# A change to a kernel

A Trainium2 kernel in raw Bass. Each change is traced through the code before it is run; then its result is given, and at the end why.

## The inputs

From the reference program:

~~~python
kernel_name = 'mk_cond_seq_d1_seqx_r2_8215a7'
~~~

The reference program's inputs, by name, type and shape:

~~~text
x: float32 [4, 1024, 512]
cond_1024: float32 [4, 512]
L0_cond_g1: float32 [1]
L0_cond_g2: float32 [1]
L0_cond_gq: float32 [1]
L0_cond_gk: float32 [1]
L0_cond_Wqkv: float32 [1536, 512]
L0_cond_bqkv: float32 [1536]
L0_cond_Wproj: float32 [512, 512]
L0_cond_bproj: float32 [512]
L0_cond_Wfc1: float32 [2048, 512]
L0_cond_bfc1: float32 [2048]
L0_cond_Wfc2: float32 [512, 2048]
L0_cond_bfc2: float32 [512]
L0_cond_Wada: float32 [3072, 512]
L0_cond_bada: float32 [3072]
~~~

## The kernel

This version passes the check below. Parts that the changes do not touch are left out, as marked.

~~~python
from contextlib import ExitStack
import concourse.bass as bass
from concourse import mybir
F32 = mybir.dt.float32
F32R = mybir.dt.float32r
ALU = mybir.AluOpType
ACT = mybir.ActivationFunctionType
P = 128
B, T, D = 4, 1024, 512
H, DH = 16, 32
FF = 4 * D
KT = D // P
HG = P // DH
NG = H // HG
CH = 512
NH = T // CH
NT = T // P
CT = CH // P
NC = B * NH
STEPS = NH * NT
BSTEPS = NG * STEPS
ADDS = NT - 1
NM = FF // P
RING = 3
EPS2 = 1e-24
# ... lines 26 to 28 left out
NA_NOW = 2 * D // CH
NA_LATER = 6 * D // CH - NA_NOW
# ... lines 31 to 34 left out
AFTER = B * BSTEPS
def v_of(t, steps):
    return "v", 0, t, steps
def k_of(g, half, steps):
    return "k", g, half, steps
def q_of(g, half, steps):
    return "q", g, half, steps
def placed(step, b, products):
    plan = []
    for kind, g, x, steps in products:
        plan.append((step, steps, b, kind, g, x))
        step += steps
    return plan
def first_half(v_steps, steps):
# ... lines 49 to 60 stand in the diff
                       k_of(1, 1, 3), v_of(6, 2), q_of(1, 1, 3), k_of(2, 1, 2), v_of(7, 2), q_of(2, 1, 3), k_of(3, 1, 3), q_of(3, 1, 3)])
for b in range(2, B):
    PLAN += placed(BSTEPS * b - 48, b, first_half(2, 3) + SECOND_HALF)
FILL = {step + i: (p, kind, b, g, x, i, steps) for p, (step, steps, b, kind, g, x) in enumerate(PLAN) for i in range(steps)}
UNIT = [(b, g, kind, x) for _, _, b, kind, g, x in PLAN if kind != "v"]
UNIT_END = [step + steps - 1 for step, steps, _, kind, _, _ in PLAN if kind != "v"]
VTILE = [(b, x) for _, _, b, kind, _, x in PLAN if kind == "v"]
VOUT = {step + steps: n for n, (step, steps) in enumerate((s, c) for s, c, _, kind, _, _ in PLAN if kind == "v")}
NUMBER = [sum(1 for q in PLAN[:p] if (q[3] == "v") == (PLAN[p][3] == "v")) for p in range(len(PLAN))]
ROWS, COMPACT, INVERT, INVERTED, SPREAD, OUT = 1, 2, 5, 5, 6, 8
# ... lines 71 to 91 stand in the diff
    step += 2
    while step in SUM_AT or step in ROWS_AT or step in TURN_AT and step >= 0:
        step += 1
    SUM_AT[step] = n
INV_AT, FIN_AT = ({step + after: n for step, n in SUM_AT.items()} for after in (1, 2))
STACK_LOAD = {}
for step, n in FIN_AT.items():
# ... lines 99 to 101 left out
    STACK_LOAD.setdefault(max(step + 1, at), []).append(n)
TAIL = max(FIN_AT) + 1
PRODUCT_OF_UNIT = [p for p, x in enumerate(PLAN) if x[3] != "v"]
# ... lines 105 to 114 stand in the diff
    return max(units) + 1, VTILE.index((b, t)) + 1
def full(ap):
# ... lines 117 to 124 stand in the diff
    gain_in = [sem(f"gain_in{n}") for n in range(4)]
# ... lines 126 to 131 stand in the diff
        def load_gain(n):
            g = ("g1", "g2", "gq", "gk")[n]
            sp.dma_start(gains[:, n:n + 1], dram[g].rearrange("(a n) -> a n", a=1).broadcast_to([P, 1])).then_inc(gain_in[n], 16)
# ... lines 135 to 145 stand in the diff
            load_gain(n)
    def gpsimd(pool):
        ident, bones = small["ident"], small["head_ones"]
        pool.memset(ident[:], 0.0).then_inc(zeroed, 1)
# ... lines 150 to 160 left out
            pool.memset(bones[r, r], 1.0).then_inc(masks, 1)
        pool.wait_ge(masks, 5 + HG)
# ... lines 163 to 176 stand in the diff
    def scalar_ready(act):
# ... lines 178 to 191 stand in the diff
        nc.vector.tensor_scalar(ce[:], ce[:], 1.0, None, ALU.add).then_inc(sig_c, 1)
        dve.wait_ge(sig_c, 1)
        nc.vector.reciprocal(cs[:], ce[:]).then_inc(sig_c, 1)
        dve.wait_ge(sig_c, 2)
        nc.vector.tensor_tensor(silu, cT[:], cs[:], ALU.mult).then_inc(silu_c, 1)
    def vector_x_gain(dve):
# ... lines 198 to 200 left out
    def vector_gains(dve):
# ... lines 202 to 214 left out
    def vector_split(dve, n):
        dve.wait_ge(high, n + 1)
        nc.vector.tensor_tensor(wq_lo[:, :, columns[n]], wstage[n][:], full(wq_hi[:, :, columns[n]]), ALU.subtract).then_inc(low, 1)
    def vector_mod(dve):
# ... lines 219 to 221 left out
        for b in range(B):
            nc.vector.tensor_tensor(mod[:, b, :], made[:, b, :], bada[:], ALU.add).then_inc(mod_ready, 1)
        dve.wait_ge(mod_ready, B)
# ... lines 225 to 232 stand in the diff
    xt, unused, h_full, v_bias, qk_bias, mod, scale1 = (mem[x] for x in ("xt", "unused", "h_full", "v_bias", "qk_bias", "mod", "scale1"))
    x_sq, x_sqc, x_inv, wq_hi, wq_lo = (mem[x] for x in ("x_sq", "x_sqc", "x_inv", "wq_hi", "wq_lo"))
    scores, pv, gemm, aux = (psum[x] for x in ("scores", "pv", "gemm", "aux"))
    ada_w = [t[:] for t in probs] + [sums[:]]
    ada_rows = [slice(i * DH, i * DH + B) for i in range(NA_LATER)]
# ... lines 238 to 243 stand in the diff
    v_mm, v_moved = sem("v_mm"), sem("v_moved")
    unit_mm, raw_done, sq_done = sem("unit_mm"), sem("raw_done"), sem("sq_done")
    ss_mm, ln_done, norm_done = sem("ss_mm"), sem("ln_done"), sem("norm_done")
    normed, part_hi, part_lo, parts_stored = sem("normed"), sem("part_hi"), sem("part_lo"), sem("parts_stored")
    k_in = [[sem(f"k_in{s}_{h}") for h in range(NH)] for s in range(2)]
    q_in = [sem(f"q_in{h}") for h in range(NH)]
    qk_mm, exp_done, pv_mm = sem("qk_mm"), sem("exp_done"), sem("pv_mm")
    added = sem("added")
    rs_mm, rows_moved, o_done, o_stored = sem("rs_mm"), sem("rows_moved"), sem("o_done"), sem("o_stored")
    rows_stored, compact_in, inverted = sem("rows_stored"), sem("compact_in"), sem("inverted")
    inverse_stored, inverse_in = sem("inverse_stored"), sem("inverse_in")
    ada_w_in = [sem(f"ada_w_in{i}") for i in range(NA_LATER)]
    ada_bias_in, ada_mm, ada_made, ada_stored = sem("ada_bias_in"), sem("ada_mm_later"), sem("ada_made"), sem("ada_stored_later")
    def bank_of_turn(n):
# ... lines 258 to 263 stand in the diff
        mlp_step, mlp_last = mlp["sync"](sp)
        def load_x(n):
            if n >= XS:
                sp.wait_ge(turned, n - XS + 1)
# ... lines 268 to 310 left out
        for L in range(START, AFTER + 1):
# ... lines 312 to 333 left out
        last = NC * NG - 1
# ... lines 335 to 340 left out
    def tensor(pe):
        mlp_last = mlp["tensor"](pe)
        issued = dict(squares=0, turns=0, rows=0)
        def qk(L, p):
# ... lines 345 to 351 left out
                    pe.wait_ge(q_in[half], 64 * (group + 1))
# ... lines 353 to 359 stand in the diff
                                      start=True, stop=True)
            mm.then_inc(qk_mm, 1)
# ... lines 362 to 367 stand in the diff
                pe.wait_ge(o_done, hh - NH + 1)
            for h in range(HG):
                mm = nc.tensor.matmul(pv[hh % NH][h * DH:(h + 1) * DH, :], v[b % 2][:, j, (g * HG + h) * DH:(g * HG + h + 1) * DH],
                                      probs[l % RING][:, h, :], start=(j == 0), stop=(j == NT - 1))
            mm.then_inc(pv_mm, 1)
# ... lines 373 to 380 stand in the diff
            pe.wait_ge(added, ADDS * (hh + 1))
            aux_free()
            for h in range(HG):
                mm = nc.tensor.matmul(aux[h * DH:(h + 1) * DH, :], small["ones"][:], sums[:, h, :], start=True, stop=True)
            mm.then_inc(rs_mm, 1)
            issued["rows"] += 1
        def sum_squares(n):
            pe.wait_ge(sq_done, n + 1)
            aux_free()
            nc.tensor.matmul(aux[:], small["head_ones"][:], squares[:], start=True, stop=True).then_inc(ss_mm, 1)
            issued["squares"] += 1
        def turn(n):
            pe.wait_ge(x_normed, n + 1)
# ... lines 394 to 400 stand in the diff
            mm.then_inc(turned, 1)
            issued["turns"] += 1
# ... lines 403 to 408 left out
        def unit_products(p, which, b, g, half, lo, hi):
            at = (0 if which == "q" else D) + g * P
            c = slice(half * CH, (half + 1) * CH)
            terms = [(w, h, k) for k in range(KT) for w, h in ((wq_hi, h_hi), (wq_hi, h_lo), (wq_lo, h_hi))]
# ... lines 413 to 418 stand in the diff
            if hi == len(terms):
                mm.then_inc(unit_mm, 1)
        def v_products(p, b, t, lo, hi):
            c = slice(t * P, (t + 1) * P)
            terms = [(h, w, k) for k in range(KT) for h, w in ((h_hi, wq_hi), (h_hi, wq_lo), (h_lo, wq_hi))]
# ... lines 424 to 429 stand in the diff
            if hi == len(terms):
                mm.then_inc(v_mm, 1)
# ... lines 432 to 443 left out
        for L in range(START, AFTER):
            if L >= 0:
                qk(L, 0)
# ... lines 447 to 465 stand in the diff
                        if k == 0:
                            pe.wait_ge(ada_w_in[i], 16)
                        mm = nc.tensor.matmul(pv[1][r, :], silu[:, k, :], ada_w[i][:, k, :], start=(k == 0), stop=(k == KT - 1))
                mm.then_inc(ada_mm, 1)
        weigh(AFTER - 1)
        mlp_last(lambda: row_sums(NC * NG - 1))
    def scalar(act):
# ... lines 473 to 478 left out
        def inverse_root(n):
            act.wait_ge(ln_done, n + 1)
            nc.scalar.activation(norms[:], norms[:], ACT.Exp, scale=-0.5, bias=small["ln_bias"][:]).then_inc(norm_done, 1)
        def square(n):
            act.wait_ge(raw_done, n + 1)
# ... lines 484 to 492 stand in the diff
                act.wait_ge(v_mm, v_tiles)
            nc.scalar.activation(h_hi[:, :, t * P:(t + 1) * P], buffer_of_turn(n)[:], ACT.Copy).then_inc(hi_done, 1)
        def exponentials(L, p):
# ... lines 496 to 500 left out
            nc.scalar.activation(probs[L % RING][:, 2 * p:2 * p + 2, :], scores[p][:], ACT.Exp,
                                 bias=small["shift"][:]).then_inc(exp_done, 1)
        def move_rows(hh):
# ... lines 504 to 506 left out
            else:
                act.wait_ge(ada_made, NA_LATER)
# ... lines 509 to 517 stand in the diff
                    act.dma_start(inverse[ada_rows[i], :], dram["bada"][cols].rearrange("(a n) -> a n", a=1).broadcast_to([B, CH])).then_inc(ada_bias_in, 16)
            if L == 0:
                setup["scalar_ready"](act)
# ... lines 521 to 527 stand in the diff
                exponentials(L, 1)
            if L in ROWS_AT:
                move_rows(ROWS_AT[L])
# ... lines 531 to 539 left out
        def split_h(n):
            c = slice(n % NT * P, (n % NT + 1) * P)
            pool.wait_ge(hi_done, n + 1)
            nc.gpsimd.tensor_tensor(h_lo[:, :, c], buffer_of_turn(n)[:], full(h_hi[:, :, c]), ALU.subtract).then_inc(lo_done, 1)
        def inverse_root(n):
            t = n % NT
            pool.wait_ge(stat_clamped, n + 1)
            nc.gpsimd.tensor_tensor(x_inv[:, t:t + 1], x_sqc[:, t:t + 1], small["minus_half"][:, 0:1], ALU.pow).then_inc(inv_done, 1)
        for L in range(START, AFTER):
# ... lines 549 to 577 left out
        def invert(hh):
            dve.wait_ge(compact_in, 16 * (hh + 1))
            nc.vector.reciprocal(compact[:], compact[:]).then_inc(inverted, 1)
# ... lines 581 to 606 left out
        def normalise(n):
            t = n % NT
            dve.wait_ge(inv_done, n + 1)
            nc.vector.tensor_scalar(xt[n % XS][:], xt[n % XS][:], x_inv[:, t:t + 1], small["x_gain"][:],
                                    ALU.mult, ALU.mult).then_inc(x_normed, 1)
# ... lines 612 to 635 left out
        for L in range(START, AFTER):
# ... lines 637 to 674 left out
        last = NC * NG - 1
        mlp_last(lambda: invert(last), lambda: output(last))
    return dict(sync=sync, tensor=tensor, scalar=scalar, gpsimd=gpsimd, vector=vector)
def build_mlp(nc, sem, small, dram, mem, psum):
    wp, w1, w2, z, act_full, act_parts = (mem[x] for x in ("wp", "w1", "w2", "z", "act_full", "act_parts"))
    wp_raw, w1_raw, w2_raw = mem["wp_raw"], mem["w1_raw"], mem["w2_raw"]
    heads, heads_parts, x_tile, y_norm, z_full = (mem[x] for x in ("heads", "heads_parts", "x_tile", "y_norm", "z_full"))
    y, y_next, result, gate1, gate2 = (mem[x] for x in ("y", "y_next", "result", "gate1", "gate2"))
    p_bias, f2_bias, f1_bias, gated_bias = (mem[x] for x in ("p_bias", "f2_bias", "f1_bias", "gated_bias"))
    mod, scale1, y_sq, y_sqc, y_inv = (mem[x] for x in ("mod_mlp", "scale1_mlp", "y_sq", "y_sqc", "y_inv"))
    heads_first = [y[:, t, :].rearrange("p (k n) -> p k n", k=KT) for t in range(CT)]
    gated = result[0][:]
    scores, pv = psum["scores"], psum["pv"]
# ... lines 688 to 690 left out
    part_lo, parts_stored, qk_mm, pv_mm, rs_mm = (sem(x) for x in ("part_lo", "parts_stored", "qk_mm", "pv_mm", "rs_mm"))
    o_done, o_stored, ada_stored, rows_moved, raw_done = (sem(x) for x in ("o_done", "o_stored", "ada_stored_later", "rows_moved", "raw_done"))
    f1_in, f2_in, p_bias_in = sem("f1_bias_in"), sem("f2_bias_in"), sem("p_bias_in")
    proj_bias_gated, x_biased, z_moved_too = sem("proj_bias_gated"), sem("x_biased"), sem("z_moved_too")
    wp_in = sem("wp_in")
    w1_in, w2_in = ([sem(f"{w}_in{i}") for i in range(NM // LOADED)] for w in ("w1", "w2"))
# ... lines 697 to 702 left out
    y_gated, y_done, y_stat, y_clamped, y_inverse = sem("y_gated"), sem("y_done"), sem("y_stat"), sem("y_clamped"), sem("y_inverse")
    mod_ready, y_normed, turned, z_moved, z_hi, z_lo = (sem(x) for x in ("mod_ready_mlp", "y_normed", "turned_mlp", "z_moved", "z_hi_done", "z_lo_done"))
# ... lines 705 to 708 left out
    SPLIT = {2 + 3 * t: t for t in range(CT)}
    PROJ = {3 + 3 * t: t for t in range(CT)}
    MAKE = {4 + 3 * t: t for t in range(CT)}
    NORM = 13
    BIAS = 2
    LAG = 2
    AHEAD1, AHEAD2 = 3, 2
# ... lines 716 to 740 left out
    def sync(sp):
        def load_heads(c, t, tile, signal):
            sp.dma_start(tile, dram["heads_out"][c, :, t * P:(t + 1) * P].rearrange("(k p) n -> p k n", p=P)).then_inc(signal, 16)
        def load_x(c, t, tile, signal):
            sp.dma_start(tile, dram["x"].rearrange("b (h n) d -> (b h) n d", h=NH)[c, t * P:(t + 1) * P, :]).then_inc(signal, 16)
        def load_gate(c):
            sp.dma_start(gate1[:], dram["ada_c"][bass.ts(c, 1), 0:D].broadcast_to([P, D])).then_inc(gate1_in, 16)
        def load_mod(c):
# ... lines 749 to 769 stand in the diff
            chunks(prepare, nothing, mlp, finish, sp.Fori)
            for s in range(2):
                sp.wait_ge(out_stored[s], 16 * NC * CT // 2)
# ... lines 773 to 789 left out
        def finish(c, t):
            sp.wait_ge(out_done, CT * c + t + 1)
            sp.dma_start(dram["out"].rearrange("b (h n) d -> (b h) n d", h=NH)[c, t * P:(t + 1) * P, :],
                         result[t % 2][:]).then_inc(out_stored[t % 2], 16)
        return step, last
# ... lines 795 to 808 stand in the diff
            nc.scalar.activation(w2[0][:, m, :], w2_raw[:, m, :], ACT.Copy).then_inc(w2_high, 1)
        def step(L):
            if L == WP_LOAD:
                act.wait_ge(pv_mm, (B - 1) * BSTEPS)
# ... lines 813 to 821 left out
            if L in W1_LOAD:
                act.wait_ge(part_lo, len(UNIT))
                load_w1(W1_LOAD[L])
            if L in W2_LOAD:
                act.wait_ge(qk_mm, 2 * STEPS * (NC * NG // NH - 1))
# ... lines 827 to 846 stand in the diff
                act.wait_ge(turned, t + 1)
                act.wait_ge(mod_ready, 1)
                if t >= 2:
                    act.wait_ge(z_lo, t - 1)
                for k in range(KT // 2, KT):
                    mv = nc.scalar.activation(z_full[t % 2][:, k, :], turn_bank(c, t, k)[:, k * P:(k + 1) * P], ACT.Identity,
                                              scale=scale1[:, k:k + 1], bias=mod[:, k:k + 1])
                mv.then_inc(z_moved_too, 1)
                act.wait_ge(z_moved_too, t + 1)
            act.wait_ge(z_moved, CT * c + t + 1)
            nc.scalar.activation(z[0][:, :, t * P:(t + 1) * P], z_full[t % 2][:], ACT.Copy).then_inc(z_hi, 1)
        def mlp(c, m):
# ... lines 859 to 861 left out
                act.wait_ge(act_lo, n - 1)
# ... lines 863 to 879 stand in the diff
            if L in HEADS_LOW:
                t = HEADS_LOW[L]
                r = slice(t * P, (t + 1) * P)
                pool.wait_ge(heads_hi, t + 1)
                nc.gpsimd.tensor_tensor(z[1][:, :, r], heads_first[t], full(z[0][:, :, r]), ALU.subtract).then_inc(heads_lo, 1)
            if L in X_BIASED:
                t = X_BIASED[L]
                if t == 0:
                    pool.wait_ge(p_bias_in, 16)
                    pool.wait_ge(gate1_in, 16)
                    nc.gpsimd.tensor_tensor(gated, gate1[:], p_bias[:], ALU.mult).then_inc(proj_bias_gated, 1)
                    pool.wait_ge(proj_bias_gated, 1)
# ... lines 892 to 903 stand in the diff
            pool.wait_ge(y_clamped, t + 1)
            nc.gpsimd.tensor_tensor(y_inv[:, t:t + 1], y_sqc[:, t:t + 1], small["minus_half"][:, 0:1], ALU.pow).then_inc(y_inverse, 1)
# ... lines 906 to 909 left out
        def turn_tile(c, t):
            r = slice(t * P, (t + 1) * P)
            pool.wait_ge(z_hi, CT * c + t + 1)
            nc.gpsimd.tensor_tensor(z[1][:, :, r], z_full[t % 2][:], full(z[0][:, :, r]), ALU.subtract).then_inc(z_lo, 1)
# ... lines 914 to 961 left out
        def turn_tile(c, t):
            pe.wait_ge(y_normed, CT * c + t + 1)
            if not (isinstance(c, int) and c == 0):
                pe.wait_ge(z_moved, CT * c + t)
            elif t == 0:
                pe.wait_ge(raw_done, len(UNIT))
            elif t == 1:
                pe.wait_ge(o_done, NC * NG - 1)
            if isinstance(c, int) and c == 1 and t == 0:
                pe.wait_ge(rows_moved, NC * NG)
            for k in range(KT):
                mm = nc.tensor.transpose(turn_bank(c, t, k)[:, k * P:(k + 1) * P], y_norm[t % 2][:, k * P:(k + 1) * P], small["ident"][:])
            mm.then_inc(turned, 1)
# ... lines 975 to 1021 left out
    def vector(dve):
        def low1(m):
            dve.wait_ge(w1_high, m + 1)
            nc.vector.tensor_tensor(w1[1][:, m, :, :], w1_raw[:, m, :, :], full(w1[0][:, m, :, :]), ALU.subtract).then_inc(w1_low, 1)
# ... lines 1026 to 1050 left out
        def square(c, t):
            n = CT * c + t
            yt = y_next[:, t, :]
            dve.wait_ge(y_done, n + 1)
            dve.wait_ge(y_stat, n)
            if not (isinstance(c, int) and c == 0):
                dve.wait_ge(y_clamped, norms_before(c))
            nc.vector.tensor_tensor_reduce(y_norm[t % 2][:], yt, yt, 1.0, 0.0, ALU.mult, ALU.add, y_sq[:, t:t + 1]).then_inc(y_stat, 1)
# ... lines 1059 to 1078 left out
        def normalise(c, t):
            nc.vector.tensor_scalar(y_norm[t % 2][:], y_next[:, t, :], y_inv[:, t:t + 1], small["y_gain"][:],
                                    ALU.mult, ALU.mult).then_inc(y_normed, 1)
# ... lines 1082 to 1087 left out
        def turn_tile(c, t):
            n = CT * c + t
            if t == 0:
                dve.wait_ge(y_inverse, norms_before(c) + 1)
                dve.wait_ge(mod_ready, c + 1)
                normalise(c, 0)
                normalise(c, 1)
            dve.wait_ge(turned, n + 1)
            if t + 2 < CT:
                normalise(c, t + 2)
            move_z(c, t, KT)
# ... lines 1099 to 1101 left out
        def mlp(c, m):
            if isinstance(c, int) and c == 0:
                if m + AHEAD1 < NM:
                    low1(m + AHEAD1)
                if m + AHEAD2 < NM:
# ... lines 1107 to 1141 stand in the diff
            take_over(-1)
            chunks(prepare, turn_tile, mlp, finish, dve.Fori)
# ... lines 1144 to 1158 left out
def place(nc):
    first = -(-nc.sbuf_base // 32) * 32
    mem = {}
    def put(name, offset, shape, dt=F32):
        mem[name] = nc.alloc_sbuf_tensor_at(name, [P] + shape, dt, offset=offset)
    def put_all(name, offset, count, shape, dt=F32, step=None):
# ... lines 1165 to 1167 left out
        mem[name] = [nc.alloc_sbuf_tensor_at(f"{name}{i}", [P] + shape, dt, offset=offset + i * (step or size)) for i in range(count)]
# ... lines 1169 to 1184 left out
    mem["v"] = [nc.alloc_sbuf_tensor_at(f"v{i}", [P, NT, D], F32, offset=at) for i, at in enumerate((a + 80 * K, c + 48 * K))]
    put_all("probs", c + 64 * K, RING, [HG, CH])
    put("sums", c + 88 * K, [HG, CH])
# ... lines 1188 to 1193 stand in the diff
    put_all("z", a + 64 * K, 2, [KT, CH], F32R)
# ... lines 1195 to 1214 left out
    for name, shape in (("compact", [SEEN]), ("qk_bias", [2 * NG]), ("mod", [B, 2 * KT]), ("scale1", [B * KT]), ("x_sq", [NT]), ("x_sqc", [NT]),
# ... lines 1216 to 1220 left out
        for n in shape:
# ... lines 1222 to 1230 stand in the diff
    dram["inverse"] = nc.dram_tensor("inverse_scratch", [HG, CH], F32, kind="Internal").ap()
    dram["heads_out"] = nc.dram_tensor("heads_out", [NC, D, CH], F32, kind="Internal").ap()
    with ExitStack() as ctx:
        small = {}
        for name, cols in (("ident", P), ("head_ones", P), ("ones", DH), ("minus_half", CT), ("ln_bias", 1), ("ln_floor", 1), ("shift", 1),
                           ("silu", KT * B), ("x_gain", 1), ("y_gain", 1), ("s_gain", 1)):
            small[name] = ctx.enter_context(nc.sbuf_tensor(name, [P, cols], F32))
        mem = place(nc)
        psum = dict(scores=[ctx.enter_context(nc.psum_tensor(f"scores{p}", [P, 2, CH], F32)) for p in range(2)],
                    pv=[ctx.enter_context(nc.psum_tensor(f"pv{h}", [P, CH], F32)) for h in range(NH)],
                    gemm=ctx.enter_context(nc.psum_tensor("gemm", [P, CH], F32)),
                    aux=ctx.enter_context(nc.psum_tensor("aux", [P, CH], F32)))
        signals = {}
        def sem(name):
            if name not in signals:
                signals[name] = ctx.enter_context(nc.semaphore(name))
            return signals[name]
# ... lines 1248 to 1265 left out
def kernel(x, cond_1024, L0_cond_g1, L0_cond_g2, L0_cond_gq, L0_cond_gk, L0_cond_Wqkv, L0_cond_bqkv, L0_cond_Wproj,
           L0_cond_bproj, L0_cond_Wfc1, L0_cond_bfc1, L0_cond_Wfc2, L0_cond_bfc2, L0_cond_Wada, L0_cond_bada):
    import numpy as np
    import concourse.bacc as bacc
# ... lines 1270 to 1282 stand in the diff
    nc = bacc.Bacc("TRN2", target_bir_lowering=False, num_devices=1, dynamic_dma_scratch_size=1024)
    args = [nc.dram_tensor(f"in_{n}", a.shape, mybir.dt.from_np(a.dtype), kind="ExternalInput").ap() for n, a in arrays.items()]
# ... lines 1285 to 1288 left out
~~~

## The check

Each version is built for the chip and then run in the instruction-level simulator with its race detector on. The run must end, and the outputs must be finite and agree with the reference within bounds. A version can fail by a data race, a semaphore race, a deadlock, NaN or inf, wrong values, a read of memory that it has not written, or a refusal by the build. The simulator fills memory that was never written with NaN and refuses most reads of bytes that still belong to an earlier tile.

## Change 1, to the kernel above

~~~diff
--- before.py
+++ after.py
@@ -49,12 +49,11 @@
     return [p for g in range(NG) for p in (k_of(g, 0, steps), q_of(g, 0, steps), v_of(g, v_steps))]
 SECOND_HALF = [k_of(0, 1, 3), q_of(0, 1, 3), v_of(4, 2), v_of(5, 2), k_of(1, 1, 3), v_of(6, 2), q_of(1, 1, 3),
                k_of(2, 1, 3), v_of(7, 2), q_of(2, 1, 3), k_of(3, 1, 3), q_of(3, 1, 3)]
-START = -22
-PLAN = [p for step, seq in ((-11, [v_of(0, 1)]), (-10, [v_of(1, 1)]), (-9, [k_of(0, 0, 1)]), (-8, [q_of(0, 0, 1)]),
-                            (-7, [v_of(2, 1)]), (-6, [v_of(3, 1)]), (-5, [k_of(0, 1, 1)]), (-4, [q_of(0, 1, 1)]), (-3, [v_of(4, 1)]))
-        for p in placed(step, 0, seq)]
+START, AFTER_LAST = -24, 2
+PLAN = placed(-18, 0, [v_of(0, 1), v_of(1, 1), v_of(2, 1), v_of(3, 1), k_of(0, 0, 1), q_of(0, 0, 1), v_of(4, 1), v_of(5, 1)])
+PLAN += placed(-9, 0, [k_of(0, 1, 1), q_of(0, 1, 1)])
 FIRST_PRODUCTS = len(PLAN)
-PLAN += placed(0, 0, [k_of(1, 0, 2), q_of(1, 0, 2), v_of(5, 1), v_of(6, 1), v_of(7, 1), k_of(1, 1, 2), k_of(2, 0, 2), q_of(2, 0, 2),
+PLAN += placed(0, 0, [v_of(6, 1), v_of(7, 2), k_of(1, 0, 2), q_of(1, 0, 2), k_of(1, 1, 2), k_of(2, 0, 2), q_of(2, 0, 2),
                       q_of(1, 1, 2), k_of(3, 0, 2), q_of(3, 0, 2), k_of(2, 1, 2), q_of(2, 1, 2), k_of(3, 1, 2), q_of(3, 1, 2)])
 PLAN += placed(27, 1, [v_of(0, 2), v_of(1, 2), k_of(0, 0, 2), q_of(0, 0, 2), k_of(1, 0, 2), v_of(2, 2), q_of(1, 0, 2), k_of(2, 0, 2),
                        q_of(2, 0, 2), v_of(3, 2), k_of(3, 0, 2), q_of(3, 0, 2), k_of(0, 1, 2), q_of(0, 1, 2), v_of(4, 2), v_of(5, 2),
@@ -71,21 +70,23 @@
 def at_row(when):
     return {NT * (hh + 1) + when: hh for hh in range(NC * NG - 1)}
 ROWS_AT, COMPACT_AT, INVERT_AT, INVERTED_AT, SPREAD_AT, OUT_AT = (at_row(x) for x in (ROWS, COMPACT, INVERT, INVERTED, SPREAD, OUT))
-STAT = [-22 + t for t in range(NT - 1)] + [-11]
-NORM = [-21 + t for t in range(NT - 1)] + [-10]
-TURN = [-21 + t for t in range(CT)] + [-14 + t for t in range(CT - 1)] + [-10] + [19, 21, 23, 27, 31, 35, 39, 45]
-HOUT = [-14 + t for t in range(NT)]
+STAT = [-24, -23, -22, -21, -20, -19, -18, -17]
+NORM = [-23, -22, -21, -20, -19, -18, -17, -16]
+TURN = [-24, -23, -22, -21, -19, -18, -17, -16] + [19, 21, 23, 27, 31, 35, 39, 45]
+HOUT = [-19, -19, -17, -17, -15, -15, -13, -13]
 for b in range(2, B):
     TURN += [BSTEPS * b - 78 + 8 * t for t in range(NT)]
 STAT += [step - 1 for step in TURN[NT:]]
 NORM += TURN[NT:]
 HOUT += [step + 1 for step in TURN[NT:]]
-SPLIT = HOUT[:NT] + [step + 1 for step in HOUT[NT:]]
-STAT_AT, NORM_AT, TURN_AT, HOUT_AT, SPLIT_AT = ({step: n for n, step in enumerate(table)} for table in (STAT, NORM, TURN, HOUT, SPLIT))
+SPLIT = [-19, -18, -17, -16, -15, -14, -13, -12] + [step + 1 for step in HOUT[NT:]]
+STAT_AT, NORM_AT, TURN_AT, SPLIT_AT = ({step: n for n, step in enumerate(table)} for table in (STAT, NORM, TURN, SPLIT))
+HOUT_ACT = {step: n for n, step in enumerate(HOUT) if n < NT and n % 2 == 1}
+HOUT_AT = {step: n for n, step in enumerate(HOUT) if n not in HOUT_ACT.values()}
 XLOAD_AT = {step + 1: n + XS for n, step in enumerate(TURN) if n + XS < B * NT}
-SPLIT_W = {"act": {-21: 0, -20: 1, -19: 2}, "dve": {-19: 0, -17: 1, -15: 2}}
-MOD_MM, GAINS, MOD_MADE = -19, -17, -15
-ADA_MM, ADA_MADE, ADA_STORED = -2, -1, 0
+SPLIT_W = {"act": {-21: 0, -18: 1, -16: 2}, "dve": {-19: 0, -17: 1, -15: 2}}
+ROW_MM, ROW_MOVED, MOD_TURN, MOD_MADE, GAINS = {-24: 0, -23: 1}, {-23: 0, -22: 1}, -22, -20, -21
+ADA_LOAD, ADA_MM, ADA_MADE, ADA_STORED = -17, -10, -9, -8
 RAW_AT = {step + 1: n for n, step in enumerate(UNIT_END)}
 SUM_AT = {}
 for n, step in enumerate(UNIT_END):
@@ -105,10 +106,12 @@
 PRODUCT_OF_V = [p for p, x in enumerate(PLAN) if x[3] == "v"]
 LOADED = 4
 WP_LOAD, WP_HIGH, WP_LOW = 194, {200 + 2 * k: k for k in range(KT)}, {201 + 2 * k: k for k in range(KT)}
-HEADS_HIGH, HEADS_LOW, X_BIASED = ({TAIL + after + 2 * t: t for t in range(CT)} for after in (5, 6, 14))
-SCALE = TAIL + 9
-W1_LOAD = {TAIL + 3 + 8 * i: i for i in range(NM // LOADED)}
-W2_LOAD = {AFTER - 11: 0, AFTER - 7: 1}
+PAIRED = max(FILL)
+HEADS_LOAD, X_LOAD = {TAIL + 7: (0, 1), TAIL + 15: (2, 3)}, {TAIL + 23: (0, 1), TAIL + 31: (2, 3)}
+HEADS_HIGH, HEADS_LOW, X_BIASED = ({TAIL + after + 2 * t: t for t in range(CT)} for after in (18, 19, 34))
+MOD_LOAD, SCALE = 2, 10
+W1_LOAD = {TAIL + 11: 0, TAIL + 27: 1}
+W2_LOAD = {TAIL + 33: 0}
 def used_before(n):
     b, t = n // NT - 1, n % NT
     units = [i for i, (ub, _, _, half) in enumerate(UNIT) if ub == b and half == t // CT]
@@ -117,8 +120,9 @@
     return ap.bitcast(F32)
 def build_setup(nc, sem, small, dram, mem, psum):
     wada, wstage, wq_hi, wq_lo = mem["wada"], mem["wstage"], mem["wq_hi"], mem["wq_lo"]
-    cT, ce, cs, gains, tmp, bada = (mem[x] for x in ("cT", "c_exp", "c_sigmoid", "gains", "tmp", "bada_cols"))
+    cT, ce, cs, gains, tmp, bada, ada_row = (mem[x] for x in ("cT", "c_exp", "c_sigmoid", "gains", "tmp", "bada_cols", "ada_row"))
     mod, scale1, aux = mem["mod"], mem["scale1"], psum["aux"]
+    row_bank = [psum["pv"][0], psum["gemm"]]
     silu = small["silu"][:].rearrange("p (k b) -> p k b", k=KT)
     columns = [slice(2 * D, 3 * D), slice(D, 2 * D), slice(0, D)]
     c_in, bias_in = sem("c_in"), sem("bias_in")
@@ -126,6 +130,7 @@
     wada_in = [sem(f"wada_in{n}") for n in range(NA_NOW)]
     wqkv_in = [sem(f"wqkv_in{n}") for n in range(3)]
     exp_c, sig_c, silu_c = sem("exp_c"), sem("sig_c"), sem("silu_c_done")
+    row_mm, row_moved = sem("row_mm"), sem("row_moved")
     mod_mm, mod_ready = sem("mod_mm"), sem("mod_ready")
     high, low, gain_chain, zeroed, masks = sem("high"), sem("low"), sem("gain_chain"), sem("zeroed"), sem("masks")
     def sync(sp, load_x):
@@ -135,11 +140,11 @@
         def load_wada(n):
             sp.dma_start(wada[:, n, :, :], dram["wadaT"][:, n * CH:(n + 1) * CH].rearrange("(k p) n -> p k n", p=P)).then_inc(wada_in[n], 16)
         sp.dma_start(cT[:], dram["cT"].rearrange("(k p) b -> p k b", p=P)).then_inc(c_in, 16)
+        load_wada(0)
         load_x(0)
         load_gain(0)
-        load_wada(0)
+        load_wada(1)
         load_x(1)
-        load_wada(1)
         load_x(2)
         sp.dma_start(bada[:], dram["badaT"]).then_inc(bias_in, 16)
         for n in range(1, 4):
@@ -163,14 +168,16 @@
     def scalar_first(act):
         def load(n):
             act.dma_start(wstage[n][:], dram["wqkvT"][:, columns[n]].rearrange("(k p) n -> p k n", p=P)).then_inc(wqkv_in[n], 16)
-        load(0)
         act.preload_act_table_set("natural_log_exp_and_others")
         act.wait_ge(c_in, 16)
         nc.scalar.activation(ce[:], cT[:], ACT.Exp, scale=-1.0).then_inc(exp_c, 1)
         act.wait_ge(wada_in[0], 16)
-        load(1)
-        load(2)
+        for n in range(3):
+            load(n)
         act.wait_ge(masks, 5 + HG)
+    def scalar_row(act, n):
+        act.wait_ge(row_mm, n + 1)
+        nc.scalar.activation(ada_row[0:B, n * CH:(n + 1) * CH], row_bank[n][0:B, :], ACT.Copy).then_inc(row_moved, 1)
     def scalar_split(act, n):
         act.wait_ge(wqkv_in[n], 16)
         nc.scalar.activation(wq_hi[:, :, columns[n]], wstage[n][:], ACT.Copy).then_inc(high, 1)
@@ -178,14 +185,16 @@
         act.wait_ge(gain_chain, 7)
     def tensor_first(pe):
         pe.wait_ge(masks, 5 + HG)
-    def tensor(pe):
+    def tensor_row(pe, n):
         pe.wait_ge(silu_c, 1)
+        pe.wait_ge(wada_in[n], 16)
+        for k in range(KT):
+            mm = nc.tensor.matmul(row_bank[n][0:B, :], silu[:, k, :], wada[:, n, k, :], start=(k == 0), stop=(k == KT - 1))
+        mm.then_inc(row_mm, 1)
+    def tensor_turn(pe):
+        pe.wait_ge(row_moved, NA_NOW)
         for j in range(2 * KT):
-            if j % KT == 0:
-                pe.wait_ge(wada_in[j // KT], 16)
-            for k in range(KT):
-                mm = nc.tensor.matmul(aux[:, j * B:(j + 1) * B], wada[:, j // KT, k, j % KT * P:(j % KT + 1) * P], silu[:, k, :],
-                                      start=(k == 0), stop=(k == KT - 1))
+            mm = nc.tensor.transpose(aux[:, j * B:(j + 1) * B], ada_row[0:B, j * P:(j + 1) * P], small["ident"][0:B, 0:B])
         mm.then_inc(mod_mm, 1)
     def vector_first(dve):
         dve.wait_ge(exp_c, 1)
@@ -225,8 +234,8 @@
         nc.vector.tensor_scalar(scale1[:].rearrange("p (b k) -> p b k", b=B), mod[:, :, KT:2 * KT], 1.0, None, ALU.add).then_inc(mod_ready, 1)
         dve.wait_ge(mod_ready, B + 1)
     return dict(sync=sync, gpsimd=gpsimd, scalar_first=scalar_first, scalar_split=scalar_split, scalar_ready=scalar_ready,
-                tensor_first=tensor_first, tensor=tensor, vector_first=vector_first, vector_x_gain=vector_x_gain,
-                vector_gains=vector_gains, vector_split=vector_split, vector_mod=vector_mod, low=low)
+                scalar_row=scalar_row, tensor_first=tensor_first, tensor_row=tensor_row, tensor_turn=tensor_turn, vector_first=vector_first, vector_x_gain=vector_x_gain,
+                vector_gains=vector_gains, vector_split=vector_split, vector_mod=vector_mod, low=low, mod_ready=mod_ready)
 def build_attention(nc, sem, small, dram, mem, psum, mlp):
     h_hi, h_lo, v, k_stack, q_stack, probs, sums = (mem[x] for x in ("h_hi", "h_lo", "v", "k_stack", "q_stack", "probs", "sums"))
     raw, squares, norms, parts, inverse, compact, o_out = (mem[x] for x in ("raw", "squares", "norms", "parts", "inverse", "compact", "o_out"))
@@ -238,6 +247,7 @@
     silu = small["silu"][:].rearrange("p (k b) -> p k b", k=KT)
     setup = build_setup(nc, sem, small, dram, mem, psum)
     const_in = sem("const_in")
+    h_moved_too = sem("h_moved_too")
     x_in = [sem(f"x_in{s}") for s in range(XS)]
     stat, stat_clamped, inv_done, x_normed = sem("stat"), sem("stat_clamped"), sem("inv_done"), sem("x_normed")
     turned, h_moved, hi_done, lo_done = sem("turned"), sem("h_moved"), sem("hi_done"), sem("lo_done")
@@ -258,6 +268,10 @@
         return scores[n % CT // 2][:, n % 2, :] if n < NT else aux
     def buffer_of_turn(n):
         return h_full if n >= NT or n % 2 == 0 else o_out[:].rearrange("p (k n) -> p k n", k=KT)
+    def moved(n):
+        if n >= NT:
+            return h_moved, n - NT // 2 + 1
+        return (h_moved if n % 2 == 0 else h_moved_too), n // 2 + 1
     def bank_of_product(p):
         return pv[0] if p < FIRST_PRODUCTS and p % 2 == 1 else gemm
     def sync(sp):
@@ -353,7 +367,8 @@
             if L > 0:
                 pe.wait_ge(exp_done, 2 * (L - 1) + p + 1)
             elif p == 0:
-                pe.wait_ge(h_moved, NT)
+                pe.wait_ge(h_moved, NT // 2)
+                pe.wait_ge(h_moved_too, NT // 2)
             for i in range(2):
                 h = 2 * p + i
                 mm = nc.tensor.matmul(scores[p][:, i, :], k_stack[s][:, h, j * P:(j + 1) * P], q_stack[half][:, h, :],
@@ -362,6 +377,9 @@
         def weigh(l):
             b, g, j, hh = l // BSTEPS, l // STEPS % NG, l % NT, l // NT
             pe.wait_ge(exp_done, 2 * l + 2)
+            if l == 0:
+                last = max(p for p in range(FIRST_PRODUCTS) if p % 2 == 1)
+                pe.wait_ge(v_moved if PLAN[last][3] == "v" else raw_done, NUMBER[last] + 1)
             if l % BSTEPS < NT:
                 pe.wait_ge(v_moved, b * NT + j + 1)
             if j == 0 and hh >= NH:
@@ -373,8 +391,8 @@
         def aux_free():
             if issued["squares"]:
                 pe.wait_ge(ln_done, issued["squares"])
-            if issued["turns"]:
-                pe.wait_ge(h_moved, issued["turns"])
+            if issued["turns"] > NT:
+                pe.wait_ge(*moved(issued["turns"] - 1))
             if issued["rows"]:
                 pe.wait_ge(rows_moved, issued["rows"])
         def row_sums(hh):
@@ -394,7 +412,7 @@
             if n >= NT:
                 aux_free()
             elif n >= CT:
-                pe.wait_ge(h_moved, n - CT + 1)
+                pe.wait_ge(h_moved if n % 2 == 0 else h_moved_too, (n - CT) // 2 + 1)
             bank = bank_of_turn(n)
             for k in range(KT):
                 mm = nc.tensor.transpose(bank[:, k * P:(k + 1) * P], xt[n % XS][:, k * P:(k + 1) * P], small["ident"][:])
@@ -413,6 +431,7 @@
             if lo == 0:
                 bank_free(p)
                 pe.wait_ge(lo_done, b * NT + (half + 1) * CT)
+                pe.wait_ge(setup["low"], 2 if which == "k" else 3)
             for n in range(lo, hi):
                 w, h, k = terms[n]
                 mm = nc.tensor.matmul(bank_of_product(p)[:], w[:, k, at:at + P], h[:, k, c], start=(n == 0), stop=(n == len(terms) - 1))
@@ -424,6 +443,7 @@
             if lo == 0:
                 bank_free(p)
                 pe.wait_ge(lo_done, b * NT + t + 1)
+                pe.wait_ge(setup["low"], 1)
             for n in range(lo, hi):
                 h, w, k = terms[n]
                 mm = nc.tensor.matmul(bank_of_product(p)[:], h[:, k, c], w[:, k, 2 * D:3 * D], start=(n == 0), stop=(n == len(terms) - 1))
@@ -447,19 +467,27 @@
             fill(L, 0)
             if L >= 0:
                 qk(L, 1)
-            if L in ROWS_AT:
+            if L in ROWS_AT and L > PAIRED:
                 row_sums(ROWS_AT[L])
             fill(L, 1)
             if L in SUM_AT:
                 sum_squares(SUM_AT[L])
+            if L in ROW_MM:
+                setup["tensor_row"](pe, ROW_MM[L])
             if L in TURN_AT:
                 turn(TURN_AT[L])
+            if L == MOD_TURN:
+                setup["tensor_turn"](pe)
             if L == NT:
                 pe.wait_ge(ada_made, NA_LATER)
-            if L > 0:
+            if L in ROWS_AT and L <= PAIRED:
+                row_sums(ROWS_AT[L])
+            if L > PAIRED:
                 weigh(L - 1)
-            if L == MOD_MM:
-                setup["tensor"](pe)
+            elif L > 0 and L % 2 == 1:
+                if L > 1:
+                    weigh(L - 2)
+                weigh(L - 1)
             if L == ADA_MM:
                 for k in range(KT):
                     for i, r in enumerate(ada_rows):
@@ -484,9 +512,18 @@
             if n > 0:
                 act.wait_ge(ss_mm, n)
             nc.scalar.activation(squares[:], raw[n % 2][:], ACT.Square).then_inc(sq_done, 1)
+        def first_h_out(n):
+            bank, h = bank_of_turn(n), buffer_of_turn(n)
+            act.wait_ge(turned, n + 1)
+            act.wait_ge(setup["mod_ready"], B + 1)
+            if n >= 2:
+                act.wait_ge(lo_done, n - 1)
+            for k in range(KT):
+                mv = nc.scalar.activation(h[:, k, :], bank[:, k * P:(k + 1) * P], ACT.Identity, scale=scale1[:, k:k + 1], bias=mod[:, 0, k:k + 1])
+            mv.then_inc(h_moved_too, 1)
         def split_h(n):
             t = n % NT
-            act.wait_ge(h_moved, n + 1)
+            act.wait_ge(*moved(n))
             if n >= NT:
                 units, v_tiles = used_before(n)
                 act.wait_ge(unit_mm, units)
@@ -509,9 +546,15 @@
             nc.scalar.activation(inverse[:], aux[:], ACT.Copy).then_inc(rows_moved, 1)
         setup["scalar_first"](act)
         for L in range(START, AFTER):
+            if L in ROW_MOVED:
+                setup["scalar_row"](act, ROW_MOVED[L])
+            if L in HOUT_ACT:
+                first_h_out(HOUT_ACT[L])
+            if L in SPLIT_AT and L < 0:
+                split_h(SPLIT_AT[L])
             if L in SPLIT_W["act"]:
                 setup["scalar_split"](act, SPLIT_W["act"][L])
-            if L == max(SPLIT_W["act"]):
+            if L == ADA_LOAD:
                 for i in range(NA_LATER):
                     cols = slice((NA_NOW + i) * CH, (NA_NOW + i + 1) * CH)
                     act.dma_start(ada_w[i], dram["wadaT"][:, cols].rearrange("(k p) n -> p k n", p=P)).then_inc(ada_w_in[i], 16)
@@ -521,7 +564,7 @@
                 act.wait_ge(ada_mm, 1)
             if L in INV_AT:
                 logarithm(INV_AT[L])
-            if L in SPLIT_AT:
+            if L in SPLIT_AT and L >= 0:
                 split_h(SPLIT_AT[L])
             if L >= 0:
                 exponentials(L, 0)
@@ -749,21 +792,23 @@
             sp.dma_start(mod[:], dram["ada_c"][c, D:3 * D].rearrange("(j p) -> p j", p=P),
                          allow_slow_non_contiguous=True).then_inc(mod_in, 16)
         def step(L):
-            if L == TAIL:
+            if L == MOD_LOAD:
+                sp.wait_ge(ada_stored, 16 * NA_LATER * NH)
+                load_mod(0)
+                sp.dma_start(f1_bias[:], dram["bfc1T"]).then_inc(f1_in, 16)
+            if L in HEADS_LOAD:
                 sp.wait_ge(part_lo, len(UNIT))
                 sp.wait_ge(parts_stored, 16 * len(UNIT))
-                sp.wait_ge(ada_stored, 16 * NA_LATER * NH)
                 sp.wait_ge(o_stored, 16 * NG * NH)
-                for t in range(CT):
+                for t in HEADS_LOAD[L]:
                     load_heads(0, t, heads_first[t], heads_first_in)
-                sp.dma_start(p_bias[:], dram["bproj"].rearrange("(a n) -> a n", a=1).broadcast_to([P, D])).then_inc(p_bias_in, 16)
-                load_gate(0)
-            if L == TAIL + 1:
-                for t in range(CT):
+                if L == min(HEADS_LOAD):
+                    load_gate(0)
+                else:
+                    sp.dma_start(p_bias[:], dram["bproj"].rearrange("(a n) -> a n", a=1).broadcast_to([P, D])).then_inc(p_bias_in, 16)
+            if L in X_LOAD:
+                for t in X_LOAD[L]:
                     load_x(0, t, y_next[:, t, :], x_first_in)
-            if L == TAIL + 2:
-                load_mod(0)
-                sp.dma_start(f1_bias[:], dram["bfc1T"]).then_inc(f1_in, 16)
         def last():
             sp.wait_ge(o_stored, 16 * NC * NG)
             sp.dma_start(f2_bias[:], dram["bfc2"].rearrange("(a n) -> a n", a=1).broadcast_to([P, D])).then_inc(f2_in, 16)
@@ -795,14 +840,12 @@
     def scalar(act):
         def load_w1(i):
             r = slice(i * LOADED, (i + 1) * LOADED)
-            for k in range(KT):
-                src = dram["wfc1T"][k * P:(k + 1) * P, i * LOADED * P:(i + 1) * LOADED * P].rearrange("p (m n) -> p m n", n=P)
-                act.dma_start(w1_raw[:, r, k, :], src).then_inc(w1_in[i], 16)
+            act.dma_start(w1_raw[:, r, :, :], dram["wfc1R"][:, r, :, :]).then_inc(w1_in[i], 16)
         def load_w2(i):
             r = slice(i * LOADED, (i + 1) * LOADED)
-            act.dma_start(w2_raw[:, r, :], dram["wfc2T"].rearrange("(m p) n -> p m n", p=P)[:, r, :]).then_inc(w2_in[i], 16)
+            act.dma_start(w2_raw[:, r, :], dram["wfc2R"][:, r, :]).then_inc(w2_in[i], 16)
         def high1(m):
-            act.wait_ge(w1_in[m // LOADED], 16 * KT)
+            act.wait_ge(w1_in[m // LOADED], 16)
             nc.scalar.activation(w1[0][:, m, :, :], w1_raw[:, m, :, :], ACT.Copy).then_inc(w1_high, 1)
         def high2(m):
             act.wait_ge(w2_in[m // LOADED], 16)
@@ -827,20 +870,33 @@
                 load_w2(W2_LOAD[L])
         def last(move_rows):
             act.wait_ge(qk_mm, 2 * AFTER)
-            for i in range(len(W2_LOAD), NM // LOADED):
+            high1(0)
+            high1(1)
+            for i in range(1, NM // LOADED):
                 load_w2(i)
-            high1(0)
-            act.preload_act_table(ACT.Gelu_apprx_tanh)
-            high1(1)
+                if i >= len(W1_LOAD):
+                    load_w1(i)
             move_rows()
+            square(0)
+            square(1)
             high1(2)
             act.wait_ge(pv_mm, AFTER)
+            square(2)
+            turn_tile(0, 0)
+            square(3)
+            turn_tile(0, 1)
+            act.preload_act_table(ACT.Gelu_apprx_tanh)
+            turn_tile(0, 2)
+            turn_tile(0, 3)
             high2(0)
             high2(1)
-            for t in range(CT):
-                turn_tile(0, t)
             act.wait_ge(f1_in, 16)
             chunks(nothing, turn_tile, mlp, nothing, act.Fori)
+        def square(t):
+            act.wait_ge(y_done, t + 1)
+            if t == 0:
+                act.wait_ge(pv_mm, AFTER - 1)
+            nc.scalar.activation(result[t % 2][:], y_next[:, t, :], ACT.Square, accum_out=y_sq[:, t:t + 1]).then_inc(y_stat, 1)
         def turn_tile(c, t):
             act.wait_ge(up_mm, NM * c)
             if isinstance(c, int) and c == 0:
@@ -863,17 +919,17 @@
             else:
                 act.wait_ge(act_lo, NM * c)
             nc.scalar.activation(act_full[m % 2][:], up[m % 2], ACT.Gelu_apprx_tanh, bias=f1_bias[:, m:m + 1]).then_inc(gelu_done, 1)
+            if isinstance(c, int) and c == 0:
+                if m + AHEAD1 < NM:
+                    high1(m + AHEAD1)
+                if m + AHEAD2 < NM:
+                    high2(m + AHEAD2)
             act.wait_ge(gelu_done, n + 1)
             if m >= 2:
                 act.wait_ge(down_mm, (NM - 1) * c + m - 1)
             else:
                 act.wait_ge(acc_mm, CT * c)
             nc.scalar.activation(act_parts[m % 2][:, 0, :], act_full[m % 2][:], ACT.Copy).then_inc(act_hi, 1)
-            if isinstance(c, int) and c == 0:
-                if m + AHEAD1 < NM:
-                    high1(m + AHEAD1)
-                if m + AHEAD2 < NM:
-                    high2(m + AHEAD2)
         return step, last
     def gpsimd(pool):
         def step(L):
@@ -892,12 +948,11 @@
                     pool.wait_ge(x_first_in, 16 * CT)
                 nc.gpsimd.tensor_tensor(y_next[:, t, :], y_next[:, t, :], gated, ALU.add).then_inc(x_biased, 1)
         def last():
-            for t in range(CT):
+            for t in range(CT - 1):
                 inverse_root(t)
-                if t >= 2:
-                    turn_tile(0, t - 2)
-            for t in range(2, CT):
-                turn_tile(0, t)
+            turn_tile(0, 0)
+            inverse_root(CT - 1)
+            turn_tile(0, 1)
             pool.wait_ge(f2_in, 16)
             chunks(prepare, turn_tile, mlp, nothing, pool.Fori)
         def inverse_root(t):
@@ -1107,35 +1162,53 @@
                     low2(m + AHEAD2)
         def first_y(t):
             dve.wait_ge(proj_mm, t + 1)
+            if t >= 2:
+                dve.wait_ge(y_stat, t - 1)
             nc.vector.tensor_tensor(result[t % 2][:], acc[t], gate1[:], ALU.mult).then_inc(proj_moved, 1)
             dve.wait_ge(proj_moved, t + 1)
             nc.vector.tensor_tensor(y_next[:, t, :], y_next[:, t, :], result[t % 2][:], ALU.add).then_inc(y_done, 1)
+        def first_clamp(t):
+            dve.wait_ge(y_stat, t + 1)
+            nc.vector.tensor_scalar(y_sqc[:, t:t + 1], y_sq[:, t:t + 1], EPS2, None, ALU.max).then_inc(y_clamped, 1)
+        def first_norm(t):
+            dve.wait_ge(y_inverse, t + 1)
             if t >= 2:
                 dve.wait_ge(turned, t - 1)
-            square(0, t)
-            dve.wait_ge(y_stat, t + 1)
-            nc.vector.tensor_scalar(y_sqc[:, t:t + 1], y_sq[:, t:t + 1], EPS2, None, ALU.max).then_inc(y_clamped, 1)
+            normalise(0, t)
         def first_z(t):
             dve.wait_ge(turned, t + 1)
             move_z(0, t, KT // 2)
+        def first_z_low(t):
+            r = slice(t * P, (t + 1) * P)
+            dve.wait_ge(z_hi, t + 1)
+            nc.vector.tensor_tensor(z[1][:, :, r], z_full[t % 2][:], full(z[0][:, :, r]), ALU.subtract).then_inc(z_lo, 1)
         def last(invert, output):
             low1(0)
+            low1(1)
             dve.wait_ge(x_biased, CT)
             dve.wait_ge(mod_ready, 1)
-            for t in range(CT):
-                first_y(t)
-                if t == 0:
-                    low1(1)
-                    dve.wait_ge(rs_mm, NC * NG)
-                elif t == 1:
-                    low1(2)
-                else:
-                    first_z(t - 2)
-                dve.wait_ge(y_inverse, t + 1)
-                normalise(0, t)
-            invert()
+            dve.wait_ge(pv_mm, AFTER - 1)
+            first_y(0)
+            first_clamp(0)
+            first_norm(0)
+            first_y(1)
+            first_clamp(1)
+            dve.wait_ge(rs_mm, NC * NG)
+            first_y(2)
+            first_norm(1)
+            first_clamp(2)
+            first_z(0)
+            first_y(3)
+            first_norm(2)
+            first_z(1)
+            first_clamp(3)
+            first_norm(3)
             first_z(2)
             first_z(3)
+            first_z_low(2)
+            first_z_low(3)
+            low1(2)
+            invert()
             output()
             low2(0)
             low2(1)
@@ -1188,6 +1261,7 @@
     put("inverse", c + 96 * K, [CH])
     put("o_out", c + 98 * K, [CH])
     put("wada", c + 32 * K, [NA_NOW, KT, CH])
+    put("ada_row", c, [NA_NOW * CH])
     mem["wstage"] = [nc.alloc_sbuf_tensor_at(f"wstage{i}", [P, KT, D], F32, offset=at)
                      for i, at in enumerate((c + 16 * K, c + 24 * K, c + 48 * K))]
     put_all("w1", a, 2, [NM, KT, P], F32R)
@@ -1222,9 +1296,9 @@
             size *= n
         s += -(-size // 32) * 32
     return mem
-def program(nc, x, cT, wadaT, bada, badaT, wqkvT, bqkv, bqkT, wprojT, bproj, wfc1T, bfc1T, wfc2T, bfc2, g1, g2, gq, gk, out):
+def program(nc, x, cT, wadaT, bada, badaT, wqkvT, bqkv, bqkT, wprojT, bproj, wfc1R, bfc1T, wfc2R, bfc2, g1, g2, gq, gk, out):
     dram = dict(x=x, cT=cT, wadaT=wadaT, bada=bada, badaT=badaT, wqkvT=wqkvT, bqkv=bqkv, bqkT=bqkT, wprojT=wprojT, bproj=bproj,
-                wfc1T=wfc1T, bfc1T=bfc1T, wfc2T=wfc2T, bfc2=bfc2, g1=g1, g2=g2, gq=gq, gk=gk, out=out)
+                wfc1R=wfc1R, bfc1T=bfc1T, wfc2R=wfc2R, bfc2=bfc2, g1=g1, g2=g2, gq=gq, gk=gk, out=out)
     dram["ada_c"] = nc.dram_tensor("ada_c", [NC, NA_LATER * CH], F32, kind="Internal").ap()
     dram["parts"] = nc.dram_tensor("parts_scratch", [B * NG * NU, 2, P, CH], F32, kind="Internal").ap()
     dram["rows"] = nc.dram_tensor("rows_scratch", [HG, CH], F32, kind="Internal").ap()
@@ -1270,13 +1344,15 @@
     from concourse.bass_utils import run_bass_kernel_spmd
     def turned(a):
         return np.ascontiguousarray(np.asarray(a).T)
+    def by_partition(a, shape, order):
+        return np.ascontiguousarray(np.asarray(a).T.reshape(shape).transpose(order))
     bqkv = np.ascontiguousarray(L0_cond_bqkv)
     arrays = {
         "x": np.ascontiguousarray(x), "cT": turned(cond_1024), "wadaT": turned(L0_cond_Wada),
         "bada": np.ascontiguousarray(L0_cond_bada), "badaT": turned(np.asarray(L0_cond_bada)[:2 * D].reshape(2 * KT, P)), "wqkvT": turned(L0_cond_Wqkv), "bqkv": bqkv,
         "bqkT": turned(bqkv[:2 * D].reshape(2 * NG, P)), "wprojT": turned(L0_cond_Wproj),
-        "bproj": np.ascontiguousarray(L0_cond_bproj), "wfc1T": turned(L0_cond_Wfc1),
-        "bfc1T": turned(np.asarray(L0_cond_bfc1).reshape(NM, P)), "wfc2T": turned(L0_cond_Wfc2),
+        "bproj": np.ascontiguousarray(L0_cond_bproj), "wfc1R": by_partition(L0_cond_Wfc1, (KT, P, NM, P), (1, 2, 0, 3)),
+        "bfc1T": turned(np.asarray(L0_cond_bfc1).reshape(NM, P)), "wfc2R": by_partition(L0_cond_Wfc2, (NM, P, D), (1, 0, 2)),
         "bfc2": np.ascontiguousarray(L0_cond_bfc2), "g1": np.ascontiguousarray(L0_cond_g1),
         "g2": np.ascontiguousarray(L0_cond_g2), "gq": np.ascontiguousarray(L0_cond_gq), "gk": np.ascontiguousarray(L0_cond_gk),
     }
~~~

### Trace

1. The diff in order.
   - START, PLAN, STAT/NORM/TURN/HOUT/SPLIT and SPLIT_W move. HOUT is divided into HOUT_AT (Vector) and HOUT_ACT (Scalar).
   - ROW_MM, MOD_TURN and the ADA steps are new or moved. HEADS, X, W1 and W2 loads move.
   - Setup makes rows in `pv[0]` and `gemm`, copies them to `ada_row`, and transposes them into `aux`.
   - `h_moved_too` and `moved(n)` are new. `aux_free`, `turn`, `qk` and `split_h` change waits. Products wait on `low`.
   - `weigh` is paired up to PAIRED. Host layouts `wfc1R` and `wfc2R` are new.
   - The tail reorders Scalar, Pool and Vector: `square` on Scalar, `first_z_low` on Vector.

2. Plan counts. The first run at -18 has eight one-step products and ends at -11. Products 8 and 9 stand at -9 and -8, so FIRST_PRODUCTS = 10. The run at 0 takes 1 + 2 + 12*2 = 27 steps and meets the run at 27. For b = 3 the start is 144; the two halves take 32 each, so PAIRED = 207. No FILL key is overwritten among these.

3. Rows. PE at -24 waits `silu_c` 1 and `wada_in[0]` 16 and writes `pv[0][0:4]`; at -23 it writes `gemm[0:4]`. Scalar copies at -23 and -22. `tensor_turn` at -22 waits `row_moved` 2. Transposes take [4,128] with a 4x4 identity into `aux[:, 4j:4j+4]`, the same layout as the old columns. Product 0 reuses `gemm` at -18, after PE has waited `row_moved` 2. No conflict there. `ada_row` takes 4 KiB at c; `wstage` begins at c+16K and `wada` at c+32K. The other owners of c are left out.

4. Could the first h tiles deadlock? Scalar -19 runs `first_h_out(1)`, waiting `turned` 2 and `mod_ready` 5. Vector makes mod at -20, giving 4+1 = 5. PE turn 4 at -19 waits `h_moved` 1 (Vector, n=0, -19); turn 5 at -18 waits `h_moved_too` 1. For n=3 at -17, `lo_done` 2 needs splits 0 and 1 at -19 and -18, both earlier on Scalar. For n=7 at -13, `lo_done` 6 needs split 5 at -14. All earlier.

5. Can two increments meet one wait? Of the first eight tiles, even ones raise `h_moved` and odd ones raise `h_moved_too`. `moved(8)` gives 8-4+1 = 5, which is four evens plus one. `moved(31)` gives 28 = 4+24. `aux_free` skips turns up to 8, correct because those turns lie in `scores`. `qk` at L=0 waits 4 and 4.

6. Weights. Scalar splits at -21, -18, -16; Vector's lows follow at -19, -17, -15. Products now wait `low` 1 (v), 2 (k) and 3 (q). `columns` is v, k, q in that order, so the counts match. k(0,0) at -14 and q(0,0) at -13 come after.

7. ADA. PE at -10 writes `pv[1]`; the first `weigh` into `pv[1]` is weigh(8) at L=9, after `ada_made` 4 at L=8. `pv[0]`: the last odd product is 9, q(0,1), with NUMBER 3, so weigh(0) waits `raw_done` 4. The ring use is closed.

8. Does pairing starve the ring of 3? L=1 weighs 0, L=3 weighs 1 and 2, L=9 weighs 7 and 8. exp(L) needs the slot of L-3: exp(4) needs weigh(1), issued at PE L=3, which itself needs only exp(2). exp(6) needs weigh(3) at PE L=5, which with weigh(4) needs exp(4). At L=207 weigh 205 and 206, at 208 weigh 207: no gap, none twice. weigh(16) at L=17 waits `o_done` 1, made at step 16. Row sums at L=9 wait additions of steps 0..7, which need exponentials, not weigh(7). No cycle.

9. Stack timing. k(1,1) ends at 8, sum 10, finish 12; it is needed at 20. q(1,1) ends 14, sum 16, finish 18; needed at 24. q(1,0) ends 6, finish 10; needed at 16. In time.

10. Tail steps. The last unit ends 207; 209 is in ROWS_AT (8*26+1), so sum 210, finish 212, TAIL = 213. W2_LOAD is at 246 and waits `qk_mm` 2*16*15 = 480, met at step 239. Heads load at 220 and 228, HIGH from 231; x at 236 and 244, X_BIASED from 247. Mod loads at L=2 after `ada_stored` 128, whose stores go out at -8. The placement of `mod_mlp` and `f1_bias` is left out.

11. Host layouts. Wfc1.T is [D,FF], shaped (k,p,m,n) and turned to (p,m,k,n), matching `w1_raw[:, m, k, :]`. Wfc2.T becomes (p,m,d). One load per piece raises `w1_in` by 16, and `high1` waits 16.

12. Tail squares. Scalar writes `result[t%2]` after `y_done` t+1; Vector's `first_y(t)` for t >= 2 waits `y_stat` t-1. Clamp t waits `y_stat` t+1. The old code wrote `y_norm[0]` before `rs_mm` and `y_norm[1]` after it; the new one does too, since `first_norm(1)` follows that wait. `result[1]` is now written by `first_y(1)` before the `rs_mm` wait. Its address is left out; only an overlap with `sums` would hurt.

13. Tail cycle test. Scalar: squares 0, 1, 2, turn 0, square 3, turns 1, 2, 3. Vector's `first_z(0)` precedes `first_y(3)`, so turn 0's wait on `z_moved` 1 and square 3's on `y_done` 4 are met. `first_norm(3)` needs `y_inverse` 4, from Pool after its `turn_tile(0, 0)`, needing `z_hi` 1 from turn 0. Met.

14. `z_lo` now has two writers. Could Vector's low 2 stand in for Pool's low 1, letting Scalar overwrite `z_full[1]` at t=3 while Pool reads it? `first_z(3)` comes before `first_z_low(2)` and itself writes half of `z_full[1]`, so `move_z` must already wait for `z_lo` 2 for its own overwrite; its lines are left out. With it, Pool's two increments precede Vector's first. Low 3 follows low 2 on Vector.

15. Tables: the Trainium skill's page on ScalarE Activation LUTs says cheap functions such as copy and identity are in every set, so Identity and Copy after the Gelu preload hold. Square runs before it.

16. Weighing: no printed line yields a fault. The riskiest access is the Scalar write of `z_full[1]` at t=3 against Pool's read, closed by `act.wait_ge(z_lo, t - 1)` together with the Vector order `first_z(3)` before `first_z_low(2)`. Left over are unseen addresses (`ada_row`, `result[1]`). The forecast is that it passes.

Verdict before the run: it passes the check (chance of passing: 75 in 100).

### Result

The version passed the check. It also gave the right result on a Trainium2 chip.

## Why change 1 passed

A near version read memory that it had not written, or went out of bounds:

~~~text
RuntimeError: Attempt to read data for sbuf tensor wq_lo_50 (id: 18) accessed memory that's uninitialized
~~~

From that version to this one:

~~~diff
--- before.py
+++ after.py
@@ -378,4 +378,7 @@
             b, g, j, hh = l // BSTEPS, l // STEPS % NG, l % NT, l // NT
             pe.wait_ge(exp_done, 2 * l + 2)
+            if l == 0:
+                last = max(p for p in range(FIRST_PRODUCTS) if p % 2 == 1)
+                pe.wait_ge(v_moved if PLAN[last][3] == "v" else raw_done, NUMBER[last] + 1)
             if l % BSTEPS < NT:
                 pe.wait_ge(v_moved, b * NT + j + 1)
@@ -429,4 +432,5 @@
                 bank_free(p)
                 pe.wait_ge(lo_done, b * NT + (half + 1) * CT)
+                pe.wait_ge(setup["low"], 2 if which == "k" else 3)
             for n in range(lo, hi):
                 w, h, k = terms[n]
@@ -440,4 +444,5 @@
                 bank_free(p)
                 pe.wait_ge(lo_done, b * NT + t + 1)
+                pe.wait_ge(setup["low"], 1)
             for n in range(lo, hi):
                 h, w, k = terms[n]
~~~

The easiest place to break is the earliest product. PE may begin `v_of(0, 1)` at step -18, and its third term per k reads `h_lo` while its second reads `wq_lo`. Two engines make these. `h_lo` comes from Pool's `split_h`, which raises `lo_done`. `wq_lo` comes from Vector's `vector_split`, which raises `low`, with `SPLIT_W["dve"]` at -19, -17 and -15. Step numbers only fix the order within one engine's program, so `lo_done` reaching 1 does not show that Vector has written the v columns of `wq_lo`.

This version adds `pe.wait_ge(setup["low"], 1)` to v products and `pe.wait_ge(setup["low"], 2 if which == "k" else 3)` to units. `columns` runs v, k, q and Vector raises `low` once per piece, so 1, 2 and 3 name exactly the pieces read.

The near version lacks both waits, and its run stopped with `wq_lo` "uninitialized". It also lacks the new wait in `weigh(0)`, but that wait orders the reuse of `pv[0]` and has no part in a read of `wq_lo`. The message names the tensor but not the instruction; an early v product is the likely reader. The rule comes from the code and the message: a read must be ordered after the engine that wrote those bytes, for example by a wait on its semaphore or on that of an engine that had waited for it. The passing run shows that these waits suffice in the simulator, and the chip gave the right result.

The trace in hindsight. The forecast was right. Step 6 decided it: it matched `low` 1, 2 and 3 to v, k and q. It did not say that `lo_done` leaves Vector's write unordered, and step 16 named a different riskiest access.

Step 12 is too strong in "only an overlap with `sums` would hurt". Scalar's `move_rows()` in the tail still writes `inverse` for `store_rows(last)` to read, and no printed wait orders `first_y(1)` behind that read, so an overlap with `inverse` could hurt.

Step 14 rested on a guess about the left-out `move_z` lines. Steps 3 and 12 left the addresses around `ada_row` and `result[1]` open. The pass shows that no fault from these was met in the checked run.

To carry over. When products are moved close to setup, check for every operand, the low weight half included, that the reading engine waits on the semaphore its own writer raises, or on one raised by an engine that had itself waited for that writer, with the count of that piece. A wait on another operand's semaphore, unless its engine had written this operand or waited for it first, or a later step number on another engine, does not order it.
